# Group-normalised residual patch convolution with top-one expert routing

A Trainium2 kernel in raw Bass, and a series of changes to it. Each change is traced through the code, then its result is given.

The kernel treats 32 images as 8 groups of 4, with 100 patches of 10 by 10 pixels per group; of the 25 places per image and channel, the 16 that lie inside the image reach the output. The Vector engine normalises a group, sums its windows for the router and cuts windows into `WIND` (the scalar engine cuts those of group 0); the sync engine sends these through `windows_dram` into `XG`, whose partitions hold three vertical taps of 32 channels and a row of ones. The tensor engine multiplies the three bf16 parts of the expert weights by a one-hot matrix, chunk by chunk, which gives each patch its own weights in `WS`, and `conv` then accumulates three horizontal taps per patch in PSUM. `turn_lot` transposes each lot of five patches into `YT`, and `finish` applies ReLU, the routing probability and the residual. Every cross-engine order is a counted semaphore, and same-engine dependences on the Vector engine go through `chain` or another semaphore.

## The reference

~~~python
import numpy as np
import jax
import jax.numpy as jnp
def _softmax(x, axis=-1):
    return jax.nn.softmax(x, axis=axis)
def _gelu(x):
    return jax.nn.gelu(x, approximate=True)
def _silu(x):
    return jax.nn.silu(x)
def _sigmoid(x):
    return jax.nn.sigmoid(x)
def _layernorm(x, axis=-1, eps=1e-05):
    m = jnp.mean(x, axis=axis, keepdims=True)
    v = jnp.var(x, axis=axis, keepdims=True)
    return (x - m) / jnp.sqrt(v + eps)
def _scatter_add(tgt, idx, src, axis=0):
    return tgt.at[idx].add(src)
def _segment_sum(src, seg, n):
    return jax.ops.segment_sum(src, seg, n)
kernel_name = 'mk_conv_preact_d1_conv_nchw64_r2_faa51e'
def setup_inputs(seed: int=0):
    np.random.seed(seed)
    _w = jnp.asarray
    def _rec_inputs():
        import jax
        import jax.numpy as jnp
        _gk = jax.random.key(seed)
        x = 7.22e-05 + 1 * jax.random.normal(jax.random.fold_in(_gk, 1), (32, 32, 32, 32), jnp.float32)
        return x
    x = _rec_inputs()
    def _L0_conv_setup():
        import jax, jax.numpy as jnp
        import numpy as np
        PS = 8
        E = 8
        def patchify(x, ps):
            B, C, h, w = x.shape
            nv, nh = (h // ps, w // ps)
            xp = jnp.pad(x, ((0, 0), (0, 0), (1, 1), (1, 1)))
            k = ps + 2
            iv = jnp.arange(nv)[:, None] * ps + jnp.arange(k)[None, :]
            ih = jnp.arange(nh)[:, None] * ps + jnp.arange(k)[None, :]
            win = xp[:, :, iv[:, None, :, None], ih[None, :, None, :]]
            return win.reshape(B * nv * nh, C, k, k)
        def unpatchify(y, h, w, ps):
            y = y[:, :, 1:-1, 1:-1]
            nv, nh = (h // ps, w // ps)
            C = y.shape[1]
            p = y.reshape(-1, C, nv * nh, ps * ps)
            B = p.shape[0]
            p = p.transpose(0, 1, 3, 2)
            p = p.reshape(B, C, ps, ps, nv, nh)
            p = p.transpose(0, 1, 4, 2, 5, 3)
            return p.reshape(B, C, h, w)
        key = jax.random.key(seed)
        k1, k2, k3 = jax.random.split(key, 3)
        C = 32
        x = jax.random.normal(k1, (32, C, 32, 32), dtype=jnp.float32)
        Wg = jax.random.normal(k2, (C, E), dtype=jnp.float32) * 0.05
        bg = jnp.zeros((E,), dtype=jnp.float32)
        Wexp = jax.random.normal(k3, (E, C, C, 3, 3), dtype=jnp.float32) * 0.05
        bexp = jnp.zeros((E, C), dtype=jnp.float32)
        return {'x': x, 'Wg': Wg, 'bg': bg, 'Wexp': Wexp, 'bexp': bexp}
    _L0_conv_all = _L0_conv_setup()
    _L0_conv_in = {k: v for k, v in _L0_conv_all.items() if k in ('Wg', 'bg', 'Wexp', 'bexp')}
    del _L0_conv_all
    return {'x': x, 'L0_conv_Wg': _L0_conv_in['Wg'], 'L0_conv_bg': _L0_conv_in['bg'], 'L0_conv_Wexp': _L0_conv_in['Wexp'], 'L0_conv_bexp': _L0_conv_in['bexp']}
def reference(x, L0_conv_Wg, L0_conv_bg, L0_conv_Wexp, L0_conv_bexp):
    import jax
    import jax.numpy as jnp
    def _L0_conv_ref(x, Wg, bg, Wexp, bexp):
        import jax, jax.numpy as jnp
        import numpy as np
        PS = 8
        E = 8
        def patchify(x, ps):
            B, C, h, w = x.shape
            nv, nh = (h // ps, w // ps)
            xp = jnp.pad(x, ((0, 0), (0, 0), (1, 1), (1, 1)))
            k = ps + 2
            iv = jnp.arange(nv)[:, None] * ps + jnp.arange(k)[None, :]
            ih = jnp.arange(nh)[:, None] * ps + jnp.arange(k)[None, :]
            win = xp[:, :, iv[:, None, :, None], ih[None, :, None, :]]
            return win.reshape(B * nv * nh, C, k, k)
        def unpatchify(y, h, w, ps):
            y = y[:, :, 1:-1, 1:-1]
            nv, nh = (h // ps, w // ps)
            C = y.shape[1]
            p = y.reshape(-1, C, nv * nh, ps * ps)
            B = p.shape[0]
            p = p.transpose(0, 1, 3, 2)
            p = p.reshape(B, C, ps, ps, nv, nh)
            p = p.transpose(0, 1, 4, 2, 5, 3)
            return p.reshape(B, C, h, w)
        B, C, H, W = x.shape
        v_pad = PS - H % PS
        h_pad = PS - W % PS
        x = jnp.pad(x, ((0, 0), (0, 0), (0, v_pad), (0, h_pad)))
        h, w = (x.shape[2], x.shape[3])
        patched = patchify(x, PS)
        feat = patched.mean(axis=(2, 3))
        logits = feat @ Wg + bg
        probs = jax.nn.softmax(logits, axis=-1)
        routing = jax.nn.one_hot(jnp.argmax(logits, axis=-1), E, dtype=probs.dtype) * probs
        def expert(w_, b_):
            y = jax.lax.conv_general_dilated(patched, w_, (1, 1), 'SAME', dimension_numbers=('NCHW', 'OIHW', 'NCHW'))
            return jax.nn.relu(y + b_[None, :, None, None])
        outs = jax.vmap(expert)(Wexp, bexp)
        combined = jnp.einsum('ne,encij->ncij', routing, outs)
        y = unpatchify(combined, h, w, PS)
        return y[:, :, :H, :W]
    def _gn(v, G=32, eps=1e-05):
        B_, C_, H_, W_ = v.shape
        g = v.reshape(B_, G, C_ // G, H_, W_)
        m = jnp.mean(g, axis=(2, 3, 4), keepdims=True)
        s = jnp.var(g, axis=(2, 3, 4), keepdims=True)
        return ((g - m) / jnp.sqrt(s + eps)).reshape(v.shape)
    def _ln_c(v, eps=1e-06):
        m = jnp.mean(v, axis=1, keepdims=True)
        s = jnp.var(v, axis=1, keepdims=True)
        return (v - m) / jnp.sqrt(s + eps)
    def _ln_t(v, eps=1e-05):
        m = jnp.mean(v, axis=-1, keepdims=True)
        s = jnp.var(v, axis=-1, keepdims=True)
        return (v - m) / jnp.sqrt(s + eps)
    def _to_tokens(v):
        B_, C_, H_, W_ = v.shape
        return v.reshape(B_, C_, H_ * W_).transpose(0, 2, 1)
    def _from_tokens(t, like):
        B_, C_, H_, W_ = like.shape
        return t.transpose(0, 2, 1).reshape(B_, C_, H_, W_)
    x = x + _L0_conv_ref(_gn(x), L0_conv_Wg, L0_conv_bg, L0_conv_Wexp, L0_conv_bexp)
    return x
_drawn_inputs = setup_inputs
def setup_inputs(seed=0):
    import zlib
    import numpy as np
    out = dict(_drawn_inputs(seed))
    spreads = {'L0_conv_bg': (0.0, 0.1), 'L0_conv_bexp': (0.0, 0.8)}
    factors = {}
    for name, (base, spread) in spreads.items():
        noise = np.random.default_rng([zlib.crc32(name.encode()), seed]).standard_normal(out[name].shape)
        drawn = base * np.exp(spread * noise) if base else spread * noise
        out[name] = jnp.asarray(drawn.astype(out[name].dtype))
    for name, factor in factors.items():
        out[name] = (out[name] * factor).astype(out[name].dtype)
    return out
~~~

## The kernel

This version passes the check below.

~~~python
from contextlib import ExitStack
import concourse.bass as bass
from concourse import mybir
B, C, H, W = 32, 32, 32, 32
E, TAPS, PS = 8, 3, 8
NB = 5
NP = NB * NB
KEEP = H // PS
GI, GROUPS = 4, B // 4
GN = GI * NP
PIX = PS * PS
WIN = PS + 2
PITCH = NB * PS + 2
KROWS = PS * WIN
KC = TAPS * C + 1
KP = KC + 1
KW = 128
NW = TAPS * C
WG = C // 16
PARTS = 3
LOT, LOTS = NB, NP // NB
CH = 5
CHUNKS = [(t, min(CH, NW - t)) for t in range(0, NW, CH)]
NCH = len(CHUNKS)
NCB = 4
XB = 4
SQ = 32
HALF = H * W // 2
C_ID, C_BG, C_CODE, C_OWNED, C_OWN, C_SPAN, C_END = 0, 64, 72, 200, 400, 656, 912
ROUTING_AT = ({11: "logits", 14: "select"}, {1: "logits", 5: "select"})
CHUNKS_AT = ((15, 16, 17, 18, 19, 20, 21, 22, 23, 24), (6, 8, 10, 12, 14, 16, 17, 19, 21, 22))
EARLY = 2
PART_LOTS = ((0, EARLY), (EARLY, LOTS))
READS = 2 * GI
LATE_AT = {4: 2, 6: 3, 8: 4}
WARM_UP = (8, 4)
FULL_ROWS = KEEP * PS + 1
def group_order(g):
    has_next, steady = g + 1 < GROUPS, min(g, 1)
    chunks = [("chunk", c) for c in range(NCH)] if has_next else []
    order = []
    for n in range(NP):
        order.append(("conv", n))
        if n in ROUTING_AT[steady] and has_next:
            order.append((ROUTING_AT[steady][n],))
        if n in CHUNKS_AT[steady]:
            order += chunks[:2]
            chunks = chunks[2:]
    return order + chunks
def build(nc, x, gates, weights, consts, ones, out):
    fp32, bf16 = mybir.dt.float32, mybir.dt.bfloat16
    ALU, ACT, AX = mybir.AluOpType, mybir.ActivationFunctionType, mybir.AxisListType
    with ExitStack() as ctx:
        def sb(name, shape, dt=fp32):
            return ctx.enter_context(nc.sbuf_tensor(name, shape, dt))
        def bank(name, banks=1):
            return ctx.enter_context(nc.psum_tensor(name, [128, 512 * banks], fp32))
        def sem(name):
            return ctx.enter_context(nc.semaphore(name))
        XG = [sb(f"XG{u}", [128, GN, KROWS]) for u in range(2)]
        WS = [sb(f"WS{u}", [128, NW, GN]) for u in range(2)]
        XT = [sb(f"XT{i}", [128, H * W]) for i in range(XB)]
        XN = sb("XN", [128, PITCH * PITCH])
        WIND = sb("WIND", [128, NP * WIN * WIN])
        YT = sb("YT", [128, 2, NP * C])
        BLK = sb("BLK", [128, H * W])
        WPF = sb("WPF", [128, NW * KP + KW - KP], bf16)
        CONST = sb("CONST", [128, C_END])
        GATE = sb("GATE", [128, 2 * E * NP])
        STATS = sb("STATS", [128, 12])
        MV = sb("MV", [128, 2])
        VAR, LN, ROOT, RSTD, NEWT = (sb(n, [128, 1]) for n in ("VAR", "LN", "ROOT", "RSTD", "NEWT"))
        SUMS = sb("SUMS", [128, NP])
        ROWS = sb("ROWS", [128, PITCH, NB])
        SHARE = sb("SHARE", [128, 2 * E])
        LOGIT, LMINUS, LEXP, LCODE = (sb(n, [128, E]) for n in ("LOGIT", "LMINUS", "LEXP", "LCODE"))
        LMAX, LSUM, LPICK, PROB = (sb(n, [128, 1]) for n in ("LMAX", "LSUM", "LPICK", "PROB"))
        HOT = sb("HOT", [128, 128], bf16)
        HOTT = sb("HOTT", [128, GN], bf16)
        PTWO = sb("PTWO", [128, 2])
        PBM = [sb(f"PBM{i}", [128, KEEP * W]) for i in range(2)]
        def wide(co, kx):
            at = (co * TAPS + kx) * KP
            return WPF[:, at:at + KW]
        IDB = CONST[:].bitcast(bf16)[:, 2 * C_ID:2 * C_ID + 128]
        BG = CONST[0:GN, C_BG:C_BG + E]
        WROW = WG * TAPS * KP
        spare = XG[1][:].rearrange("p n k -> p (n k)")
        W0 = spare[:, 0:WROW]
        WPART = spare[:, 1024:1024 + PARTS * WROW // 2].bitcast(bf16).rearrange("p (t f) -> p t f", t=PARTS)
        conv_bank = [bank(f"conv_bank{i}") for i in range(NCB)]
        chunk_bank = [bank(f"chunk_bank{i}") for i in range(NCB)]
        windows_dram = [nc.dram_tensor(f"windows{u}", (GI * C * NP, WIN * WIN), fp32).ap() for u in range(2)]
        x_loaded = [sem(f"x_loaded{i}") for i in range(XB)]
        w_loaded, const_loaded, gate_loaded = sem("w_loaded"), sem("const_loaded"), sem("gate_loaded")
        half_loaded = [sem(f"half_loaded{h}") for h in range(2)]
        rest_ready, part_ready, wp_loaded = sem("rest_ready"), sem("part_ready"), sem("wp_loaded")
        wind_zeroed, pads_set, wp_zeroed = sem("wind_zeroed"), sem("pads_set"), sem("wp_zeroed")
        ones_set = [sem(f"ones_set{u}") for u in range(2)]
        chain = sem("chain")
        var_ready, ln_done, root_ready = sem("var_ready"), sem("ln_done"), sem("root_ready")
        normalised = sem("normalised")
        strip_ready, windows_written = sem("strip_ready"), sem("windows_written")
        share_ready = sem("share_ready")
        early_filled, late_filled = sem("early_filled"), sem("late_filled")
        part_loaded = [[sem(f"part_loaded{u}_{part}") for part in range(2)] for u in range(2)]
        logits_done = sem("logits_done")
        centred, exp_done = sem("centred"), sem("exp_done")
        onehot_ready, select_done, select_copied = sem("onehot_ready"), sem("select_done"), sem("select_copied")
        prob_ready, prob_done, prob_copied = sem("prob_ready"), sem("prob_done"), sem("prob_copied")
        chunk_done, chunk_copied, chunk_copied_dve = sem("chunk_done"), sem("chunk_copied"), sem("chunk_copied_dve")
        conv_done, lot_turned = sem("conv_done"), sem("lot_turned")
        out_ready, out_stored = sem("out_ready"), sem("out_stored")
        x_rows = x.rearrange("(g b) c h w -> g (b c) (h w)", b=GI)
        out_rows = out.rearrange("(g b) c h w -> g (b c) (h w)", b=GI)
        def middle_tap(u, lot):
            first, middle, third = (XG[u][ky * C:(ky + 1) * C].rearrange("p (b n) k -> p b n k", b=GI)
                                    [:, :, lot * LOT:(lot + 1) * LOT] for ky in range(TAPS))
            return [(middle[:, :, :, 0:KROWS - WIN], first[:, :, :, WIN:KROWS]),
                    (middle[:, :, :, KROWS - WIN:KROWS], third[:, :, :, KROWS - 2 * WIN:KROWS - WIN])]
        def copied(g, c):
            if g > 0:
                return chunk_copied, NCH // 2 + (g - 1) * NCH + c + 1
            return (chunk_copied_dve if c % 2 else chunk_copied), c // 2 + 1
        def x_arrived(g):
            return x_loaded[g % XB], 32 * (g // XB + (g % XB > 0))
        def writes_done(g):
            return 16 * KEEP * (g + 1)
        def weights_of(g, c):
            t, n = CHUNKS[c]
            return WS[g % 2][0:KC, t:t + n, :], chunk_bank[c % NCB][0:KC, 0:n * GN].rearrange("p (t n) -> p t n", n=GN)
        def window_copies():
            area, row = WIN * WIN, NP * WIN * WIN
            copies = [(bass.AP(WIND, KEEP * area, [[row, 128], [NB * area, KEEP], [WIN, WIN]]),
                       bass.AP(XN, KEEP * PS, [[PITCH * PITCH, 128], [PS * PITCH, KEEP], [PITCH, WIN]])),
                      (bass.AP(WIND, KEEP * NB * area, [[row, 128], [area, NB], [1, WIN]]),
                       bass.AP(XN, KEEP * PS * PITCH, [[PITCH * PITCH, 128], [PS, NB], [1, WIN]]))]
            copies += [(bass.AP(WIND, v * NB * area, [[row, 128], [area, KEEP], [WIN, WIN], [1, WIN]]),
                        bass.AP(XN, v * PS * PITCH, [[PITCH * PITCH, 128], [PS, KEEP], [PITCH, WIN], [1, WIN]]))
                       for v in range(KEEP)]
            return copies
        block = ctx.enter_context(nc.Block())
        @block.sync
        def _(sp):
            def load_x(g):
                for h in range(2):
                    half = slice(h * HALF, (h + 1) * HALF)
                    sp.dma_start(XT[g % XB][:, half], x_rows[g][:, half]
                                 ).then_inc(half_loaded[h] if g == 0 else x_loaded[g % XB], 16)
            def write_strip(g, v):
                u, last = g % 2, NP if v == KEEP - 1 else (v + 1) * NB
                if g > 1 and v == 0:
                    for part in range(2):
                        sp.wait_ge(part_loaded[u][part], 16 * READS * (g // 2))
                sp.wait_ge(strip_ready, g * KEEP + v + 1)
                sp.dma_start(windows_dram[u].rearrange("(p k) w -> p k w", k=NP)[:, v * NB:last, :],
                             WIND[:, v * NB * WIN * WIN:last * WIN * WIN].rearrange("p (k w) -> p k w", w=WIN * WIN)
                             ).then_inc(windows_written, 16)
            def write_windows(g):
                for v in range(KEEP):
                    write_strip(g, v)
            def read_patches(g):
                u = g % 2
                sp.wait_ge(windows_written, writes_done(g))
                for part, (lo, hi) in enumerate(PART_LOTS):
                    if g > 1:
                        sp.wait_ge(conv_done, LOTS * (g - 2) + hi)
                    for b in range(GI):
                        some = slice(b * NP + lo * LOT, b * NP + hi * LOT)
                        for ky in (0, 2):
                            sp.dma_start(XG[u][ky * C:(ky + 1) * C, some],
                                         windows_dram[u].rearrange("(n j) w -> j n w", j=C)
                                         [:, some, ky * WIN:ky * WIN + KROWS]
                                         ).then_inc(part_loaded[u][part], 16)
            def stores(g):
                for q in range(2):
                    sp.wait_ge(out_ready, g * 2 + q + 1)
                    sp.dma_start(out_rows[g][:, q * HALF:(q + 1) * HALF],
                                 XT[g % XB][:, q * HALF:(q + 1) * HALF]).then_inc(out_stored, 16)
            def spread(part):
                sp.wait_ge(part_ready, part + 1)
                if part == 0:
                    sp.wait_ge(wp_zeroed, 1)
                sp.dma_start(WPF[part * E:(part + 1) * E, 0:NW * KP],
                             WPART[:, part, :]).then_inc(wp_loaded, 16)
            def set_ones(u):
                sp.dma_start(XG[u][TAPS * C:KC].rearrange("p n k -> p (n k)"), ones).then_inc(ones_set[u], 16)
            load_x(0)
            set_ones(0)
            spread(0)
            load_x(1)
            spread(1)
            write_strip(0, 0)
            spread(2)
            for v in range(1, KEEP):
                write_strip(0, v)
            read_patches(0)
            load_x(2)
            write_windows(1)
            sp.wait_ge(wp_loaded, 16 * PARTS)
            set_ones(1)
            read_patches(1)
            load_x(3)
            for g in range(GROUPS):
                if g > 0:
                    stores(g - 1)
                if g > 0 and g + XB - 1 < GROUPS:
                    sp.wait_ge(out_stored, 32 * g)
                    load_x(g + XB - 1)
                if g + 2 < GROUPS:
                    write_windows(g + 2)
                    read_patches(g + 2)
            stores(GROUPS - 1)
            sp.wait_ge(out_stored, 32 * GROUPS)
        @block.gpsimd
        def _(pool):
            nc.gpsimd.memset(WPF[:].bitcast(fp32), 0.0).then_inc(wp_zeroed, 1)
            area = WIN * WIN
            edges = (bass.AP(WIND, KEEP * area, [[NP * area, 128], [NB * area, KEEP], [1, area]]),
                     WIND[:, KEEP * NB * area:NP * area])
            for part in range(PARTS - 1):
                pool.wait_ge(part_ready, part + 1)
                if part == 1:
                    pool.wait_ge(normalised, 1)
                nc.gpsimd.tensor_tensor(W0, W0, WPART[:, part, :], ALU.subtract).then_inc(rest_ready, 1)
                if part == 0:
                    for edge in edges:
                        nc.gpsimd.memset(edge, 0.0).then_inc(wind_zeroed, 1)
            pool.wait_ge(rest_ready, PARTS - 1)
            nc.gpsimd.tensor_copy(WPART[:, PARTS - 1, :], W0).then_inc(part_ready, 1)
        @block.vector
        def _(dve):
            steps = [0]
            def then_next(ins):
                steps[0] += 1
                ins.then_inc(chain, 1)
                dve.wait_ge(chain, steps[0])
            def statistics(g):
                if g > 0:
                    dve.wait_ge(*x_arrived(g))
                for h in range(2):
                    if g == 0:
                        dve.wait_ge(half_loaded[h], 16)
                    last = nc.vector.bn_stats(STATS[:, 6 * h:6 * h + 6], XT[g % XB][:, HALF * h:HALF * (h + 1)])
                then_next(last)
                then_next(nc.vector.bn_aggr(MV[:], STATS[:]))
                nc.vector.tensor_scalar(VAR[:], MV[:, 1:2], 1e-5, None, ALU.add).then_inc(var_ready, 1)
            def deviation(g):
                dve.wait_ge(root_ready, g + 1)
                then_next(nc.vector.scalar_tensor_tensor(NEWT[:], ROOT[:], ROOT[:], VAR[:], ALU.mult, ALU.mult))
                then_next(nc.vector.tensor_scalar(NEWT[:], NEWT[:], -0.5, 1.5, ALU.mult, ALU.add))
                then_next(nc.vector.tensor_tensor(RSTD[:], ROOT[:], NEWT[:], ALU.mult))
            def normalise(g):
                if g > 0:
                    dve.wait_ge(strip_ready, KEEP * g)
                inside = bass.AP(XN, PITCH + 1, [[PITCH * PITCH, 128], [PITCH, H], [1, W]])
                nc.vector.tensor_scalar(inside, XT[g % XB][:].rearrange("p (h w) -> p h w", w=W),
                                        MV[:, 0:1], RSTD[:],
                                        ALU.subtract, ALU.mult).then_inc(normalised, 1)
                dve.wait_ge(normalised, g + 1)
            def windows(g):
                dve.wait_ge(windows_written, writes_done(g - 1))
                copies = window_copies()
                for to, source in copies[:2]:
                    nc.vector.tensor_copy(to, source)
                for to, source in copies[2:]:
                    nc.vector.tensor_copy(to, source).then_inc(strip_ready, 1)
            def sums(g):
                then_next(nc.vector.tensor_reduce(
                    ROWS[:, 0:FULL_ROWS, :],
                    bass.AP(XN, 0, [[PITCH * PITCH, 128], [PITCH, FULL_ROWS], [PS, NB], [1, WIN]]), AX.X, ALU.add))
                then_next(nc.vector.tensor_reduce(
                    SUMS[:].rearrange("p (v h) -> p v h", v=NB),
                    bass.AP(ROWS, 0, [[PITCH * NB, 128], [PS * NB, NB], [1, NB], [NB, WIN]]), AX.X, ALU.add))
                product = BLK[:, 0:2 * E * NP].rearrange("p (e k) -> p e k", k=NP)
                then_next(nc.vector.tensor_tensor(product, bass.AP(SUMS, 0, [[NP, 128], [0, 2 * E], [1, NP]]),
                                                  GATE[:].rearrange("p (e k) -> p e k", k=NP), ALU.mult))
                nc.vector.tensor_reduce(SHARE[:], product, AX.X, ALU.add).then_inc(share_ready, 1)
            def routing(g):
                dve.wait_ge(logits_done, g + 1)
                then_next(nc.vector.scalar_tensor_tensor(LOGIT[0:GN], chunk_bank[0][0:GN, 0:E],
                                                         1.0 / (WIN * WIN), BG, ALU.mult, ALU.add))
                then_next(nc.vector.tensor_reduce(LMAX[0:GN], LOGIT[0:GN], AX.X, ALU.max))
                nc.vector.tensor_scalar(LMINUS[0:GN], LOGIT[0:GN], LMAX[0:GN], None,
                                        ALU.subtract).then_inc(centred, 1)
                dve.wait_ge(centred, g + 1)
                then_next(nc.vector.scalar_tensor_tensor(LCODE[0:GN], LMINUS[0:GN], 0.0,
                                                         CONST[0:GN, C_CODE:C_CODE + E], ALU.is_ge, ALU.mult))
                then_next(nc.vector.tensor_reduce(LPICK[0:GN], LCODE[0:GN], AX.X, ALU.min))
                nc.vector.tensor_scalar(HOT[0:GN], CONST[0:GN, C_CODE:C_CODE + 128], LPICK[0:GN], None, ALU.is_equal).then_inc(onehot_ready, 1)
                dve.wait_ge(exp_done, g + 1)
                nc.vector.reciprocal(PROB[0:GN], LSUM[0:GN]).then_inc(prob_ready, 1)
            def selection(g):
                dve.wait_ge(select_done, g + 1)
                nc.vector.tensor_copy(HOTT[:], chunk_bank[1][:, 0:GN]).then_inc(select_copied, 1)
            def probabilities(g):
                dve.wait_ge(prob_done, g + 1)
                nc.vector.tensor_copy(PTWO[:], chunk_bank[3][:, 0:2]).then_inc(prob_copied, 1)
            def prob_map(g):
                dve.wait_ge(prob_copied, g + 1)
                span = [CONST[:, C_SPAN + KEEP * W * i:C_SPAN + KEEP * W * (i + 1)] for i in range(2)]
                then_next(nc.vector.tensor_scalar(PBM[g % 2][:], span[0], PTWO[:, 0:1], None, ALU.mult))
                then_next(nc.vector.scalar_tensor_tensor(PBM[g % 2][:], span[1], PTWO[:, 1:2], PBM[g % 2][:],
                                                         ALU.mult, ALU.add))
            def early_lots(g):
                u = g % 2
                dve.wait_ge(part_loaded[u][0], 16 * READS * (g // 2 + 1))
                for lot in range(EARLY):
                    for to, source in middle_tap(u, lot):
                        last = nc.vector.tensor_copy(to, source)
                    last.then_inc(early_filled, 1)
            def turn_lot(g, lot):
                at = g * LOTS + lot
                dve.wait_ge(conv_done, at + 1)
                to = bass.AP(YT, lot * LOT * C, [[2 * NP * C, 128], [C, LOT], [NP * C, 2], [1, C]])
                nc.vector.transpose(to, conv_bank[at % NCB][:, 0:LOT * PIX].rearrange("p (n s q) -> p n s q", s=2, q=SQ)
                                    ).then_inc(lot_turned, 1)
            def finish(g):
                dve.wait_ge(lot_turned, (g + 1) * LOTS)
                blocks = bass.AP(YT, 0, [[2 * NP * C, 128], [NB, KEEP], [1, KEEP], [NP * C, 2], [NP, C]])
                then_next(nc.vector.transpose(
                    bass.AP(BLK, 0, [[H * W, 128], [PS * W, KEEP], [PS, KEEP], [W, PS], [1, PS]]), blocks))
                for v in range(KEEP):
                    prob = bass.AP(PBM[g % 2], v * W, [[KEEP * W, 128], [0, PS], [1, W]])
                    strip = BLK[:, v * PS * W:(v + 1) * PS * W].rearrange("p (i h) -> p i h", i=PS)
                    last = nc.vector.scalar_tensor_tensor(strip, strip, 0.0, prob, ALU.max, ALU.mult)
                then_next(last)
                for q in range(2):
                    rows = XT[g % XB][:, q * HALF:(q + 1) * HALF]
                    nc.vector.tensor_tensor(rows, BLK[:, q * HALF:(q + 1) * HALF], rows, ALU.add).then_inc(out_ready, 1)
            def first_chunk(c):
                dve.wait_ge(chunk_done, c + 1)
                to, source = weights_of(0, c)
                nc.vector.tensor_copy(to, source).then_inc(chunk_copied_dve, 1)
            for region in (XN[:], HOT[:], ROWS[:]):
                nc.vector.memset(region, 0.0).then_inc(pads_set, 1)
            statistics(0)
            deviation(0)
            dve.wait_ge(pads_set, 3)
            normalise(0)
            dve.wait_ge(gate_loaded, 16)
            sums(0)
            statistics(1)
            dve.wait_ge(const_loaded, 16)
            routing(0)
            selection(0)
            for c in range(1, NCH, 2):
                first_chunk(c)
            early_lots(0)
            probabilities(0)
            prob_map(0)
            deviation(1)
            normalise(1)
            sums(1)
            windows(1)
            for g in range(GROUPS):
                if g + 1 < GROUPS:
                    routing(g + 1)
                if g + 2 < GROUPS:
                    statistics(g + 2)
                if g + 1 < GROUPS:
                    selection(g + 1)
                    probabilities(g + 1)
                if g > 0:
                    finish(g - 1)
                if g + 1 < GROUPS:
                    prob_map(g + 1)
                turn_lot(g, 0)
                if g + 2 < GROUPS:
                    deviation(g + 2)
                    normalise(g + 2)
                    windows(g + 2)
                turn_lot(g, 1)
                if g + 2 < GROUPS:
                    sums(g + 2)
                turn_lot(g, 2)
                turn_lot(g, 3)
                if g + 1 < GROUPS:
                    early_lots(g + 1)
                turn_lot(g, 4)
            finish(GROUPS - 1)
        @block.scalar
        def _(act):
            def root(g):
                act.wait_ge(var_ready, g + 1)
                nc.scalar.activation(LN[:], VAR[:], ACT.Ln).then_inc(ln_done, 1)
                act.wait_ge(ln_done, g + 1)
                nc.scalar.activation(ROOT[:], LN[:], ACT.Exp, scale=-0.5).then_inc(root_ready, 1)
            def exponent(g):
                act.wait_ge(centred, g + 1)
                nc.scalar.activation(LEXP[0:GN], LMINUS[0:GN], ACT.Exp, accum_out=LSUM[0:GN]).then_inc(exp_done, 1)
            def chunk(g, c):
                act.wait_ge(chunk_done, g * NCH + c + 1)
                to, source = weights_of(g, c)
                nc.scalar.copy(to, source).then_inc(chunk_copied, 1)
            def late_lot(g, lot):
                act.wait_ge(part_loaded[g % 2][1], 16 * READS * (g // 2 + 1))
                for to, source in middle_tap(g % 2, lot):
                    last = nc.scalar.copy(to, source)
                last.then_inc(late_filled, 1)
            act.dma_start(W0, weights).then_inc(w_loaded, 16)
            nc.scalar.preload_act_table_set("natural_log_exp_and_others")
            act.dma_start(CONST[:], consts).then_inc(const_loaded, 16)
            act.dma_start(GATE[:], gates).then_inc(gate_loaded, 16)
            act.wait_ge(w_loaded, 16)
            nc.scalar.copy(WPART[:, 0, :], W0).then_inc(part_ready, 1)
            root(0)
            act.wait_ge(rest_ready, 1)
            nc.scalar.copy(WPART[:, 1, :], W0).then_inc(part_ready, 1)
            act.wait_ge(wind_zeroed, 2)
            act.wait_ge(normalised, 1)
            copies = window_copies()
            for to, source in copies[:2]:
                nc.scalar.copy(to, source)
            for to, source in copies[2:]:
                nc.scalar.copy(to, source).then_inc(strip_ready, 1)
            root(1)
            exponent(0)
            for c in range(0, NCH, 2):
                chunk(0, c)
            for g in range(GROUPS):
                for step in group_order(g):
                    if step[0] == "logits":
                        exponent(g + 1)
                        if g + 2 < GROUPS:
                            root(g + 2)
                    elif step[0] == "conv" and step[1] in LATE_AT:
                        late_lot(g, LATE_AT[step[1]])
                    elif step[0] == "chunk":
                        chunk(g + 1, step[1])
        @block.tensor
        def _(pe):
            def logits(g):
                pe.wait_ge(share_ready, g + 1)
                for i in range(2):
                    last = nc.tensor.matmul(chunk_bank[0][0:GN, 0:E],
                                            CONST[:, C_OWNED + GN * i:C_OWNED + GN * (i + 1)],
                                            SHARE[:, E * i:E * (i + 1)], start=i == 0, stop=i == 1)
                last.then_inc(logits_done, 1)
            def select(g):
                pe.wait_ge(onehot_ready, g + 1)
                nc.tensor.matmul(chunk_bank[1][:, 0:GN], HOT[0:GN, :], IDB[0:GN, 0:GN],
                                 start=True, stop=True).then_inc(select_done, 1)
            def probabilities(g):
                pe.wait_ge(prob_ready, g + 1)
                if g > 0:
                    pe.wait_ge(prob_copied, g)
                for i in range(2):
                    last = nc.tensor.matmul(chunk_bank[3][:, i:i + 1],
                                            CONST[0:GN, C_OWN + 128 * i:C_OWN + 128 * (i + 1)],
                                            PROB[0:GN], start=True, stop=True)
                last.then_inc(prob_done, 1)
            def chunk(g, c):
                t, n = CHUNKS[c]
                if c == 0:
                    pe.wait_ge(select_copied, g + 1)
                if c == 3 and g > 0:
                    pe.wait_ge(prob_copied, g + 1)
                if c >= NCB:
                    pe.wait_ge(*copied(g, c - NCB))
                for j in range(n):
                    kx, co = divmod(t + j, C)
                    last = nc.tensor.matmul(chunk_bank[c % NCB][:, j * GN:(j + 1) * GN],
                                            wide(co, kx), HOTT[:], start=True, stop=True)
                last.then_inc(chunk_done, 1)
            def conv(g, n):
                at = g * LOTS + n // LOT
                for kx in range(TAPS):
                    for b in range(GI):
                        patch = b * NP + n
                        o = conv_bank[at % NCB][b * C:(b + 1) * C, n % LOT * PIX:(n % LOT + 1) * PIX]
                        taps = bass.AP(XG[g % 2], patch * KROWS + kx, [[GN * KROWS, KC], [WIN, PS], [1, PS]])
                        last = nc.tensor.matmul(o, WS[g % 2][0:KC, kx * C:(kx + 1) * C, patch], taps,
                                                start=kx == 0, stop=kx == TAPS - 1)
                return last
            def warm_up(times):
                wide = CONST[:].bitcast(bf16)
                for _ in range(times):
                    nc.tensor.matmul(conv_bank[NCB - 1][:], wide[:, 0:128], wide[:, 0:512], start=True, stop=True)
            pe.wait_ge(const_loaded, 16)
            pe.wait_ge(normalised, 1)
            warm_up(WARM_UP[0])
            logits(0)
            warm_up(WARM_UP[1])
            select(0)
            pe.wait_ge(wp_loaded, 16 * PARTS)
            for c in range(NCH):
                chunk(0, c)
            for g in range(GROUPS):
                for c in (NCH - 2, NCH - 1):
                    pe.wait_ge(*copied(g, c))
                if g == 0:
                    probabilities(0)
                if g < 2:
                    pe.wait_ge(ones_set[g], 16)
                for step in group_order(g):
                    if step[0] == "conv":
                        n = step[1]
                        at = g * LOTS + n // LOT
                        if n % LOT == 0 and n < EARLY * LOT:
                            pe.wait_ge(early_filled, g * EARLY + n // LOT + 1)
                        if n % LOT == 0 and n >= EARLY * LOT:
                            pe.wait_ge(late_filled, g * (LOTS - EARLY) + (n // LOT - EARLY + 1))
                        if n % LOT == 0 and at >= NCB:
                            pe.wait_ge(lot_turned, at - NCB + 1)
                        last = conv(g, n)
                        if n % LOT == LOT - 1:
                            last.then_inc(conv_done, 1)
                    elif step[0] == "logits":
                        logits(g + 1)
                    elif step[0] == "select":
                        select(g + 1)
                        probabilities(g + 1)
                    else:
                        chunk(g + 1, step[1])
def constants(bg):
    import numpy as np
    c = np.zeros((128, C_END), np.float32)
    one = np.float32(1.0).view(np.uint32) >> 16
    c[:, C_ID:C_ID + 64] = (np.eye(128) * one).astype(np.uint16).view(np.float32)
    c[:, C_BG:C_BG + E] = bg
    for b in range(GI):
        for ch in range(C):
            p, first = b * C + ch, NP * ch // C
            for i in range(2):
                if first + i < NP:
                    c[b * NP + first + i, C_OWN + 128 * i + p] = 1.0
                    c[p, C_OWNED + GN * i + b * NP + first + i] = 1.0
                for v in range(KEEP):
                    for h in range(KEEP):
                        own = (NP * ch + NB * v + h) // C == first + i
                        at = C_SPAN + KEEP * W * i + v * W + h * PS
                        c[p, at:at + PS] = float(own)
    c[:, C_CODE:C_CODE + 128] = 1.0
    for part in range(PARTS):
        c[:, C_CODE + part * E:C_CODE + (part + 1) * E] = np.arange(E) - E
    return c
def gate_layout(wg):
    import numpy as np
    m = NP * np.arange(C)[:, None] + np.arange(NP)[None, :]
    second = m // C - m[:, :1] // C
    rows = np.transpose(wg[m % C], (0, 2, 1))
    out = np.stack([np.where((second == i)[:, None, :], rows, np.float32(0)) for i in range(2)], 1)
    return np.ascontiguousarray(np.tile(out.reshape(C, 2 * E * NP), (GI, 1)), np.float32)
def weight_layout(wexp, bexp):
    import numpy as np
    out = np.zeros((E, C, TAPS, KP), np.float32)
    out[:, :, :, 0:TAPS * C] = np.transpose(wexp, (0, 1, 4, 3, 2)).reshape(E, C, TAPS, TAPS * C)
    out[:, :, 0, TAPS * C] = bexp
    return out.reshape(E * C // WG, WG * TAPS * KP)
def kernel(x, L0_conv_Wg, L0_conv_bg, L0_conv_Wexp, L0_conv_bexp):
    import numpy as np
    import concourse.bacc as bacc
    from concourse.bass_utils import run_bass_kernel_spmd
    nc = bacc.Bacc("TRN2", target_bir_lowering=False, num_devices=1)
    given = {"x": x, "gates": gate_layout(np.asarray(L0_conv_Wg)),
             "weights": weight_layout(np.asarray(L0_conv_Wexp), np.asarray(L0_conv_bexp))}
    arrays = {name: np.ascontiguousarray(a) for name, a in given.items()}
    arrays["consts"] = constants(np.asarray(L0_conv_bg))
    arrays["ones"] = np.ones((1, GN * KROWS), np.float32)
    args = [nc.dram_tensor(name, a.shape, mybir.dt.from_np(a.dtype), kind="ExternalInput").ap()
            for name, a in arrays.items()]
    out = nc.dram_tensor("out", (B, C, H, W), mybir.dt.float32, kind="ExternalOutput").ap()
    build(nc, *args, out)
    result = run_bass_kernel_spmd(nc, [arrays], core_ids=[0])
    return result.results[0]["out"]
~~~

## The check

Each version is built for the chip and then run in the instruction-level simulator with its race detector on. The run must end, and the outputs must be finite and agree with the reference within bounds. A version can fail by a data race (a PSUM bank conflict among them), a semaphore race, a deadlock, NaN or inf, wrong values, a read of memory that it has not written, or a refusal by the build. The simulator fills memory that was never written with NaN and refuses most reads of bytes that still belong to an earlier tile.

## Change 1, to the kernel above

~~~diff
--- before.py
+++ after.py
@@ -100,7 +100,7 @@
         chain = sem("chain")
         var_ready, ln_done, root_ready = sem("var_ready"), sem("ln_done"), sem("root_ready")
         normalised = sem("normalised")
-        strip_ready, windows_written = sem("strip_ready"), sem("windows_written")
+        strip_ready, windows_ready, windows_written = sem("strip_ready"), sem("windows_ready"), sem("windows_written")
         share_ready = sem("share_ready")
         early_filled, late_filled = sem("early_filled"), sem("late_filled")
         part_loaded = [[sem(f"part_loaded{u}_{part}") for part in range(2)] for u in range(2)]
@@ -123,9 +123,11 @@
                 return chunk_copied, NCH // 2 + (g - 1) * NCH + c + 1
             return (chunk_copied_dve if c % 2 else chunk_copied), c // 2 + 1
         def x_arrived(g):
-            return x_loaded[g % XB], 32 * (g // XB + (g % XB > 0))
+            return x_loaded[g % XB], 16 * (g // XB + (g % XB > 0))
+        def windows_copied(g):
+            return (windows_ready, g) if g > 0 else (strip_ready, KEEP)
         def writes_done(g):
-            return 16 * KEEP * (g + 1)
+            return 16 * (KEEP + g)
         def weights_of(g, c):
             t, n = CHUNKS[c]
             return WS[g % 2][0:KC, t:t + n, :], chunk_bank[c % NCB][0:KC, 0:n * GN].rearrange("p (t n) -> p t n", n=GN)
@@ -143,22 +145,21 @@
         @block.sync
         def _(sp):
             def load_x(g):
-                for h in range(2):
-                    half = slice(h * HALF, (h + 1) * HALF)
-                    sp.dma_start(XT[g % XB][:, half], x_rows[g][:, half]
-                                 ).then_inc(half_loaded[h] if g == 0 else x_loaded[g % XB], 16)
-            def write_strip(g, v):
-                u, last = g % 2, NP if v == KEEP - 1 else (v + 1) * NB
-                if g > 1 and v == 0:
+                sp.dma_start(XT[g % XB][:], x_rows[g]).then_inc(x_loaded[g % XB], 16)
+            def write_windows(g):
+                u = g % 2
+                sp.wait_ge(*windows_copied(g))
+                if g > 1:
                     for part in range(2):
                         sp.wait_ge(part_loaded[u][part], 16 * READS * (g // 2))
-                sp.wait_ge(strip_ready, g * KEEP + v + 1)
-                sp.dma_start(windows_dram[u].rearrange("(p k) w -> p k w", k=NP)[:, v * NB:last, :],
+                sp.dma_start(windows_dram[u].rearrange("(p k) w -> p (k w)", k=NP), WIND[:]
+                             ).then_inc(windows_written, 16)
+            def write_strip(v):
+                last = NP if v == KEEP - 1 else (v + 1) * NB
+                sp.wait_ge(strip_ready, v + 1)
+                sp.dma_start(windows_dram[0].rearrange("(p k) w -> p k w", k=NP)[:, v * NB:last, :],
                              WIND[:, v * NB * WIN * WIN:last * WIN * WIN].rearrange("p (k w) -> p k w", w=WIN * WIN)
                              ).then_inc(windows_written, 16)
-            def write_windows(g):
-                for v in range(KEEP):
-                    write_strip(g, v)
             def read_patches(g):
                 u = g % 2
                 sp.wait_ge(windows_written, writes_done(g))
@@ -185,15 +186,17 @@
                              WPART[:, part, :]).then_inc(wp_loaded, 16)
             def set_ones(u):
                 sp.dma_start(XG[u][TAPS * C:KC].rearrange("p n k -> p (n k)"), ones).then_inc(ones_set[u], 16)
-            load_x(0)
+            for h in range(2):
+                sp.dma_start(XT[0][:, h * HALF:(h + 1) * HALF],
+                             x_rows[0][:, h * HALF:(h + 1) * HALF]).then_inc(half_loaded[h], 16)
             set_ones(0)
             spread(0)
             load_x(1)
             spread(1)
-            write_strip(0, 0)
+            write_strip(0)
             spread(2)
             for v in range(1, KEEP):
-                write_strip(0, v)
+                write_strip(v)
             read_patches(0)
             load_x(2)
             write_windows(1)
@@ -252,7 +255,7 @@
                 then_next(nc.vector.tensor_tensor(RSTD[:], ROOT[:], NEWT[:], ALU.mult))
             def normalise(g):
                 if g > 0:
-                    dve.wait_ge(strip_ready, KEEP * g)
+                    dve.wait_ge(*windows_copied(g - 1))
                 inside = bass.AP(XN, PITCH + 1, [[PITCH * PITCH, 128], [PITCH, H], [1, W]])
                 nc.vector.tensor_scalar(inside, XT[g % XB][:].rearrange("p (h w) -> p h w", w=W),
                                         MV[:, 0:1], RSTD[:],
@@ -260,11 +263,9 @@
                 dve.wait_ge(normalised, g + 1)
             def windows(g):
                 dve.wait_ge(windows_written, writes_done(g - 1))
-                copies = window_copies()
-                for to, source in copies[:2]:
-                    nc.vector.tensor_copy(to, source)
-                for to, source in copies[2:]:
-                    nc.vector.tensor_copy(to, source).then_inc(strip_ready, 1)
+                for to, source in window_copies():
+                    last = nc.vector.tensor_copy(to, source)
+                last.then_inc(windows_ready, 1)
             def sums(g):
                 then_next(nc.vector.tensor_reduce(
                     ROWS[:, 0:FULL_ROWS, :],
@@ -399,9 +400,9 @@
                     last = nc.scalar.copy(to, source)
                 last.then_inc(late_filled, 1)
             act.dma_start(W0, weights).then_inc(w_loaded, 16)
-            nc.scalar.preload_act_table_set("natural_log_exp_and_others")
             act.dma_start(CONST[:], consts).then_inc(const_loaded, 16)
             act.dma_start(GATE[:], gates).then_inc(gate_loaded, 16)
+            nc.scalar.preload_act_table_set("natural_log_exp_and_others")
             act.wait_ge(w_loaded, 16)
             nc.scalar.copy(WPART[:, 0, :], W0).then_inc(part_ready, 1)
             root(0)
~~~

The change loads each later image group with one DMA, writes each later group's windows with one DMA signalled by the new `windows_ready`, and moves the activation-table preload. Two things are to be checked: whether the thresholds of `x_arrived` and `writes_done` equal the increments that `x_loaded` and `windows_written` receive, and whether `windows_ready` orders all copies in `windows` before the DMA and the next `normalise`.

`load_x` issues one DMA per group with `.then_inc(x_loaded[g % XB], 16)`; group 0 arrives on `half_loaded` instead. Slot 1 stands at 16 after group 1 and 32 after group 5, and `x_arrived` asks 16 * (0 + 1) and 16 * (1 + 1). Slot 0 gets its first 16 from group 4, and 16 * (1 + 0) asks that. `windows_written` receives four strips of 16 for group 0 and 16 per later group, which is `16 * (KEEP + g)`: 64, 80, up to 176. `windows` waits `writes_done(g - 1)`, so no later group's increment fills a count early.

In `windows` six disjoint copies run on the Vector engine and the sixth raises `windows_ready`. The Trainium skill (PSUM — Partial Sum Buffer) calls that queue strict FIFO with updates fired on completion, so a count of g means groups 1 to g are copied. `write_windows(g)` waits for g, and `normalise(g)` for g - 1.

`windows_copied(0)` asks `strip_ready` for 4, and the scalar engine's four strip copies supply 4. No line asks for more. The table preload still precedes the first `nc.scalar.copy`.

Verdict: it passes the check.

Result: the version passed the check.

## Change 2, to the kernel above

~~~diff
--- before.py
+++ after.py
@@ -28,10 +28,12 @@
 HALF = H * W // 2
 C_ID, C_BG, C_CODE, C_OWNED, C_OWN, C_SPAN, C_END = 0, 64, 72, 200, 400, 656, 912
 ROUTING_AT = ({11: "logits", 14: "select"}, {1: "logits", 5: "select"})
-CHUNKS_AT = ((15, 16, 17, 18, 19, 20, 21, 22, 23, 24), (6, 8, 10, 12, 14, 16, 17, 19, 21, 22))
+CHUNKS_AT = ((14, 17, 19, 22, 24), (7, 12, 14, 17, 19))
+BURST = NCB
 EARLY = 2
 PART_LOTS = ((0, EARLY), (EARLY, LOTS))
 READS = 2 * GI
+PAIRED = (3, 4)
 LATE_AT = {4: 2, 6: 3, 8: 4}
 WARM_UP = (8, 4)
 FULL_ROWS = KEEP * PS + 1
@@ -58,7 +60,7 @@
         def sem(name):
             return ctx.enter_context(nc.semaphore(name))
         XG = [sb(f"XG{u}", [128, GN, KROWS]) for u in range(2)]
-        WS = [sb(f"WS{u}", [128, NW, GN]) for u in range(2)]
+        WS = [sb(f"WS{u}", [128, 2, NW, GN // 2]) for u in range(2)]
         XT = [sb(f"XT{i}", [128, H * W]) for i in range(XB)]
         XN = sb("XN", [128, PITCH * PITCH])
         WIND = sb("WIND", [128, NP * WIN * WIN])
@@ -128,7 +130,12 @@
             return 16 * KEEP * (g + 1)
         def weights_of(g, c):
             t, n = CHUNKS[c]
-            return WS[g % 2][0:KC, t:t + n, :], chunk_bank[c % NCB][0:KC, 0:n * GN].rearrange("p (t n) -> p t n", n=GN)
+            return (WS[g % 2][0:KC, :, t:t + n, :].rearrange("p i t j -> p t i j"),
+                    chunk_bank[c % NCB][0:KC, 0:n * GN].rearrange("p (t i j) -> p t i j", i=2, j=GN // 2))
+        def weights_at(g, kx, b, n, images):
+            half = GN // 2
+            at = b % 2 * NW * half + kx * half + b // 2 * NP + n
+            return bass.AP(WS[g % 2], at, [[NW * GN, KC], [TAPS * half, images * C]])
         def window_copies():
             area, row = WIN * WIN, NP * WIN * WIN
             copies = [(bass.AP(WIND, KEEP * area, [[row, 128], [NB * area, KEEP], [WIN, WIN]]),
@@ -313,8 +320,16 @@
                 at = g * LOTS + lot
                 dve.wait_ge(conv_done, at + 1)
                 to = bass.AP(YT, lot * LOT * C, [[2 * NP * C, 128], [C, LOT], [NP * C, 2], [1, C]])
-                nc.vector.transpose(to, conv_bank[at % NCB][:, 0:LOT * PIX].rearrange("p (n s q) -> p n s q", s=2, q=SQ)
-                                    ).then_inc(lot_turned, 1)
+                then_next(nc.vector.transpose(to, conv_bank[at % NCB][:, 0:LOT * PIX].rearrange("p (n s q) -> p n s q", s=2, q=SQ)
+                                    ))
+                for b in range(1, GI, 2):
+                    some = slice(b * C, (b + 1) * C)
+                    pairs = len(PAIRED)
+                    to = YT[some, :, (lot * LOT + PAIRED[0]) * C:(lot * LOT + PAIRED[0] + pairs) * C
+                            ].rearrange("p s (n c) -> p n s c", c=C)
+                    last = nc.vector.transpose(to, conv_bank[at % NCB][some, LOT * PIX:(LOT + pairs) * PIX]
+                                               .rearrange("p (n s q) -> p n s q", s=2, q=SQ))
+                last.then_inc(lot_turned, 1)
             def finish(g):
                 dve.wait_ge(lot_turned, (g + 1) * LOTS)
                 blocks = bass.AP(YT, 0, [[2 * NP * C, 128], [NB, KEEP], [1, KEEP], [NP * C, 2], [NP, C]])
@@ -459,18 +474,27 @@
                 if c >= NCB:
                     pe.wait_ge(*copied(g, c - NCB))
                 for j in range(n):
-                    kx, co = divmod(t + j, C)
+                    co, kx = divmod(t + j, TAPS)
                     last = nc.tensor.matmul(chunk_bank[c % NCB][:, j * GN:(j + 1) * GN],
                                             wide(co, kx), HOTT[:], start=True, stop=True)
                 last.then_inc(chunk_done, 1)
             def conv(g, n):
                 at = g * LOTS + n // LOT
+                paired = n % LOT in PAIRED
                 for kx in range(TAPS):
-                    for b in range(GI):
+                    for half in range(2 if paired else 0):
+                        first = 2 * half * NP + n
+                        here = n % LOT * PIX
+                        across = (LOT + PAIRED.index(n % LOT)) * PIX - here
+                        o = bass.AP(conv_bank[at % NCB], half * 2 * C * 512 + here, [[512, 2 * C], [across, 2], [1, PIX]])
+                        taps = bass.AP(XG[g % 2], first * KROWS + kx,
+                                       [[GN * KROWS, KC], [NP * KROWS, 2], [WIN, PS], [1, PS]])
+                        last = nc.tensor.matmul(o, weights_at(g, kx, 2 * half, n, 2), taps, start=kx == 0, stop=kx == TAPS - 1)
+                    for b in range(0 if paired else GI):
                         patch = b * NP + n
                         o = conv_bank[at % NCB][b * C:(b + 1) * C, n % LOT * PIX:(n % LOT + 1) * PIX]
                         taps = bass.AP(XG[g % 2], patch * KROWS + kx, [[GN * KROWS, KC], [WIN, PS], [1, PS]])
-                        last = nc.tensor.matmul(o, WS[g % 2][0:KC, kx * C:(kx + 1) * C, patch], taps,
+                        last = nc.tensor.matmul(o, weights_at(g, kx, b, n, 1), taps,
                                                 start=kx == 0, stop=kx == TAPS - 1)
                 return last
             def warm_up(times):
@@ -517,7 +541,8 @@
     import numpy as np
     c = np.zeros((128, C_END), np.float32)
     one = np.float32(1.0).view(np.uint32) >> 16
-    c[:, C_ID:C_ID + 64] = (np.eye(128) * one).astype(np.uint16).view(np.float32)
+    order = np.arange(GN).reshape(GI // 2, 2, NP).transpose(1, 0, 2).reshape(-1)
+    c[0:GN, C_ID:C_ID + GN // 2] = np.ascontiguousarray(np.eye(GN)[:, order] * one, np.uint16).view(np.float32)
     c[:, C_BG:C_BG + E] = bg
     for b in range(GI):
         for ch in range(C):
~~~

The change pairs images in one matmul for patches listed in `PAIRED`, reorders `WS` and the identity columns to suit, and moves the chunk positions. Two things are to be checked: whether `weights_of`, `weights_at` and the permuted `IDB` agree on each image's place in `WS`, and whether `turn_lot` takes every odd image's paired result from the `conv_bank` columns where `conv` put it.

`weights_of` moves bank column 50i + j of a slot to place (i, slot, j) of `WS`. That column comes from the same column of `HOTT`, which `select` forms through `IDB`; column 50i + 25a + n picks row `order[m]` = (2a + i) * 25 + n, image b = 2a + i. `weights_at` starts at 4800 * (b % 2) + 50 * kx + 25 * (b // 2) + n and steps 150, three slots, which fits `divmod(t + j, TAPS)`. After 32 steps it has moved 4800, exactly one i, so 64 columns are an even image and then its odd neighbour.

A paired matmul writes 64 partitions and two blocks: even pixels at column 192 or 256, odd pixels 128 further, at 320 or 384. Odd weights own the upper 32 partitions, so odd image b lies at partition 32b, columns 320 to 447. `turn_lot` reads exactly these into patches 3 and 4, after `then_next` has waited for the full transpose. `lot_turned` rises on the last transpose of a strict FIFO queue.

Five positions place ten chunks, and `return order + chunks` appends ten, identically for both engines.

Verdict: it passes the check.

Result: the version passed the check.

## Change 3, on top of change 2

~~~diff
--- before.py
+++ after.py
@@ -46,8 +46,8 @@
         if n in ROUTING_AT[steady] and has_next:
             order.append((ROUTING_AT[steady][n],))
         if n in CHUNKS_AT[steady]:
-            order += chunks[:2]
-            chunks = chunks[2:]
+            order += chunks[:BURST]
+            chunks = chunks[BURST:]
     return order + chunks
 def build(nc, x, gates, weights, consts, ones, out):
     fp32, bf16 = mybir.dt.float32, mybir.dt.bfloat16
@@ -60,7 +60,7 @@
         def sem(name):
             return ctx.enter_context(nc.semaphore(name))
         XG = [sb(f"XG{u}", [128, GN, KROWS]) for u in range(2)]
-        WS = [sb(f"WS{u}", [128, 2, NW, GN // 2]) for u in range(2)]
+        WS = [sb(f"WS{u}", [128, NW, GN]) for u in range(2)]
         XT = [sb(f"XT{i}", [128, H * W]) for i in range(XB)]
         XN = sb("XN", [128, PITCH * PITCH])
         WIND = sb("WIND", [128, NP * WIN * WIN])
@@ -130,12 +130,7 @@
             return 16 * KEEP * (g + 1)
         def weights_of(g, c):
             t, n = CHUNKS[c]
-            return (WS[g % 2][0:KC, :, t:t + n, :].rearrange("p i t j -> p t i j"),
-                    chunk_bank[c % NCB][0:KC, 0:n * GN].rearrange("p (t i j) -> p t i j", i=2, j=GN // 2))
-        def weights_at(g, kx, b, n, images):
-            half = GN // 2
-            at = b % 2 * NW * half + kx * half + b // 2 * NP + n
-            return bass.AP(WS[g % 2], at, [[NW * GN, KC], [TAPS * half, images * C]])
+            return WS[g % 2][0:KC, t:t + n, :], chunk_bank[c % NCB][0:KC, 0:n * GN].rearrange("p (t n) -> p t n", n=GN)
         def window_copies():
             area, row = WIN * WIN, NP * WIN * WIN
             copies = [(bass.AP(WIND, KEEP * area, [[row, 128], [NB * area, KEEP], [WIN, WIN]]),
@@ -235,6 +230,12 @@
                         nc.gpsimd.memset(edge, 0.0).then_inc(wind_zeroed, 1)
             pool.wait_ge(rest_ready, PARTS - 1)
             nc.gpsimd.tensor_copy(WPART[:, PARTS - 1, :], W0).then_inc(part_ready, 1)
+            for g in range(1, GROUPS):
+                pool.wait_ge(part_loaded[g % 2][0], 16 * READS * (g // 2 + 1))
+                for lot in range(EARLY):
+                    for to, source in middle_tap(g % 2, lot):
+                        last = nc.gpsimd.tensor_copy(to, source)
+                    last.then_inc(early_filled, 1)
         @block.vector
         def _(dve):
             steps = [0]
@@ -320,8 +321,8 @@
                 at = g * LOTS + lot
                 dve.wait_ge(conv_done, at + 1)
                 to = bass.AP(YT, lot * LOT * C, [[2 * NP * C, 128], [C, LOT], [NP * C, 2], [1, C]])
-                then_next(nc.vector.transpose(to, conv_bank[at % NCB][:, 0:LOT * PIX].rearrange("p (n s q) -> p n s q", s=2, q=SQ)
-                                    ))
+                nc.vector.transpose(to, conv_bank[at % NCB][:, 0:LOT * PIX].rearrange("p (n s q) -> p n s q", s=2, q=SQ)
+                                    )
                 for b in range(1, GI, 2):
                     some = slice(b * C, (b + 1) * C)
                     pairs = len(PAIRED)
@@ -390,8 +391,6 @@
                     sums(g + 2)
                 turn_lot(g, 2)
                 turn_lot(g, 3)
-                if g + 1 < GROUPS:
-                    early_lots(g + 1)
                 turn_lot(g, 4)
             finish(GROUPS - 1)
         @block.scalar
@@ -474,7 +473,7 @@
                 if c >= NCB:
                     pe.wait_ge(*copied(g, c - NCB))
                 for j in range(n):
-                    co, kx = divmod(t + j, TAPS)
+                    kx, co = divmod(t + j, C)
                     last = nc.tensor.matmul(chunk_bank[c % NCB][:, j * GN:(j + 1) * GN],
                                             wide(co, kx), HOTT[:], start=True, stop=True)
                 last.then_inc(chunk_done, 1)
@@ -482,6 +481,9 @@
                 at = g * LOTS + n // LOT
                 paired = n % LOT in PAIRED
                 for kx in range(TAPS):
+                    if n == 0 and kx > 0:
+                        for c in range(((kx + 1) * C - 1) // CH - 1, ((kx + 1) * C - 1) // CH + 1):
+                            pe.wait_ge(*copied(g, c))
                     for half in range(2 if paired else 0):
                         first = 2 * half * NP + n
                         here = n % LOT * PIX
@@ -489,12 +491,13 @@
                         o = bass.AP(conv_bank[at % NCB], half * 2 * C * 512 + here, [[512, 2 * C], [across, 2], [1, PIX]])
                         taps = bass.AP(XG[g % 2], first * KROWS + kx,
                                        [[GN * KROWS, KC], [NP * KROWS, 2], [WIN, PS], [1, PS]])
-                        last = nc.tensor.matmul(o, weights_at(g, kx, 2 * half, n, 2), taps, start=kx == 0, stop=kx == TAPS - 1)
+                        two = bass.AP(WS[g % 2], kx * C * GN + first, [[NW * GN, KC], [NP, 2], [GN, C]])
+                        last = nc.tensor.matmul(o, two, taps, start=kx == 0, stop=kx == TAPS - 1)
                     for b in range(0 if paired else GI):
                         patch = b * NP + n
                         o = conv_bank[at % NCB][b * C:(b + 1) * C, n % LOT * PIX:(n % LOT + 1) * PIX]
                         taps = bass.AP(XG[g % 2], patch * KROWS + kx, [[GN * KROWS, KC], [WIN, PS], [1, PS]])
-                        last = nc.tensor.matmul(o, weights_at(g, kx, b, n, 1), taps,
+                        last = nc.tensor.matmul(o, WS[g % 2][0:KC, kx * C:(kx + 1) * C, patch], taps,
                                                 start=kx == 0, stop=kx == TAPS - 1)
                 return last
             def warm_up(times):
@@ -511,7 +514,8 @@
             for c in range(NCH):
                 chunk(0, c)
             for g in range(GROUPS):
-                for c in (NCH - 2, NCH - 1):
+                first_done = (C - 1) // CH
+                for c in (first_done - 1, first_done) if g > 0 else (NCH - 2, NCH - 1):
                     pe.wait_ge(*copied(g, c))
                 if g == 0:
                     probabilities(0)
@@ -541,8 +545,7 @@
     import numpy as np
     c = np.zeros((128, C_END), np.float32)
     one = np.float32(1.0).view(np.uint32) >> 16
-    order = np.arange(GN).reshape(GI // 2, 2, NP).transpose(1, 0, 2).reshape(-1)
-    c[0:GN, C_ID:C_ID + GN // 2] = np.ascontiguousarray(np.eye(GN)[:, order] * one, np.uint16).view(np.float32)
+    c[:, C_ID:C_ID + 64] = (np.eye(128) * one).astype(np.uint16).view(np.float32)
     c[:, C_BG:C_BG + E] = bg
     for b in range(GI):
         for ch in range(C):
~~~

The change restores the old `WS` layout, issues chunks in bursts, moves later early lots to GpSimd, splits the weight waits by `kx`, and drops a chain wait in `turn_lot`. Two things are to be checked: whether the two overlapping transposes into `YT` are ordered without that wait, and whether the `copied` waits cover every chunk whose `WS` slots each `kx` of `conv` reads.

The first transpose of `turn_lot` writes patches 0 to 4 of a lot on 128 partitions of `YT`; the next writes patches 3 and 4 on partitions 32 to 63, with no semaphore between them. The overlap is left unordered, a fault that only a run can meet.

With `divmod(t + j, C)` tap 0 of `conv` reads slots 0 to 31, tap 1 ends at slot 63 and tap 2 at 95. These lie in chunks 31 // 5 = 6, 12 and 19. The waits name chunks 5 and 6, 11 and 12, 18 and 19, and the scalar engine copies later groups in chunk order, so every slot read is covered.

What decides is `two = bass.AP(WS[g % 2], kx * C * GN + first, [[NW * GN, KC], [NP, 2], [GN, C]])`. Behind the partition dimension stand step 25 with count 2 and step 100 with count 32. A matmul's stationary operand may have one free dimension. These two merge only if the outer step is 32 * 100 = 3200, and it is 25. `conv(0, 3)` is the first paired patch, so the build refuses the matmul there, before any transpose is simulated.

Verdict: the build refuses it.

Result: the version was refused by the build.

~~~text
AssertionError: matmul: the stationary operand (lhsT) lowers to [[9600, 97], [25, 2], [100, 32]], which must be a [K, M] pattern with exactly one free dimension (got 3 dims including the partition dim); slice or rearrange lhsT so its free dims merge (the compiler back end: "RHS AP can only have one free dimension")
  line 592, in kernel: build(nc, *args, out)
  line 445, in build: @block.tensor
  line 534, in _: last = conv(g, n)
  line 495, in conv: last = nc.tensor.matmul(o, two, taps, start=kx == 0, stop=kx == TAPS - 1)
~~~

## Change 4, on top of change 2

~~~diff
--- before.py
+++ after.py
@@ -46,8 +46,8 @@
         if n in ROUTING_AT[steady] and has_next:
             order.append((ROUTING_AT[steady][n],))
         if n in CHUNKS_AT[steady]:
-            order += chunks[:2]
-            chunks = chunks[2:]
+            order += chunks[:BURST]
+            chunks = chunks[BURST:]
     return order + chunks
 def build(nc, x, gates, weights, consts, ones, out):
     fp32, bf16 = mybir.dt.float32, mybir.dt.bfloat16
@@ -474,7 +474,7 @@
                 if c >= NCB:
                     pe.wait_ge(*copied(g, c - NCB))
                 for j in range(n):
-                    co, kx = divmod(t + j, TAPS)
+                    kx, co = divmod(t + j, C)
                     last = nc.tensor.matmul(chunk_bank[c % NCB][:, j * GN:(j + 1) * GN],
                                             wide(co, kx), HOTT[:], start=True, stop=True)
                 last.then_inc(chunk_done, 1)
~~~

The change issues chunks in bursts of `BURST` and makes `chunk` derive `kx` and `co` with `divmod(t + j, C)`. Two things are to be checked: whether the slot order that `chunk` writes into `WS` is the one that `weights_at` steps through, and whether each `chunk_bank` in a burst is copied out before it is written again, with the tensor and scalar engines following one order.

`weights_of` stores slot s = t + j in order, and `divmod(t + j, C)` now fills slot s with kx = s // 32 and co = s % 32. `weights_at` starts at `kx * half` and steps `TAPS * half`, 150 elements or three slots, so it takes channel co of tap kx from slot 3 * co + kx. For tap 0, channel 1 reads slot 3, which holds channel 3 of tap 0; channel 11 reads slot 33, which holds channel 1 of tap 1. Only slots 0 and 95 agree. The bias sits in the tap 0 blocks, now slots 0 to 31: channels 0 to 9 add three biases, channel 10 adds two, and channels 11 to 31 add none.

Five positions with four chunks each place all 20. Chunk c from 4 on waits `copied(g, c - NCB)`, the copy of the same bank in the burst before. The scalar engine walks the same `group_order`, so both engines meet the chunks in one order and each bank is emptied before reuse.

The program ends with finite output and ordered accesses, but `conv` multiplies patches by misplaced weights, so the values are wrong.

Verdict: it gives wrong values.

Result: the version gave wrong values.

~~~text
output 0 (32, 32, 32, 32): relative error 9.061e-02 (under 2e-2 is asked for); farthest at (25, 25, 30, 26): -0.003576934337615967 for -0.6610327959060669
~~~

## Change 5, on top of change 2

~~~diff
--- before.py
+++ after.py
@@ -46,8 +46,8 @@
         if n in ROUTING_AT[steady] and has_next:
             order.append((ROUTING_AT[steady][n],))
         if n in CHUNKS_AT[steady]:
-            order += chunks[:2]
-            chunks = chunks[2:]
+            order += chunks[:BURST]
+            chunks = chunks[BURST:]
     return order + chunks
 def build(nc, x, gates, weights, consts, ones, out):
     fp32, bf16 = mybir.dt.float32, mybir.dt.bfloat16
@@ -235,6 +235,12 @@
                         nc.gpsimd.memset(edge, 0.0).then_inc(wind_zeroed, 1)
             pool.wait_ge(rest_ready, PARTS - 1)
             nc.gpsimd.tensor_copy(WPART[:, PARTS - 1, :], W0).then_inc(part_ready, 1)
+            for g in range(1, GROUPS):
+                pool.wait_ge(part_loaded[g % 2][0], 16 * READS * (g // 2 + 1))
+                for lot in range(EARLY):
+                    for to, source in middle_tap(g % 2, lot):
+                        last = nc.gpsimd.tensor_copy(to, source)
+                    last.then_inc(early_filled, 1)
         @block.vector
         def _(dve):
             steps = [0]
@@ -390,8 +396,6 @@
                     sums(g + 2)
                 turn_lot(g, 2)
                 turn_lot(g, 3)
-                if g + 1 < GROUPS:
-                    early_lots(g + 1)
                 turn_lot(g, 4)
             finish(GROUPS - 1)
         @block.scalar
~~~

The change issues chunks in bursts of `BURST` and moves the early middle-tap copies of groups 1 onward from the vector engine to GpSimd. Two things are to be checked: whether `early_filled` and `part_loaded` order the GpSimd writes to `XG` against the patch loads and `conv` reads of the right group, and whether the bursts leave the waits on `copied`, `prob_copied` and `chunk_done` satisfiable.

`early_lots(0)` raises `early_filled` twice, and the GpSimd loop twice per group from 1 to 7. Group g owns counts 2g + 1 and 2g + 2, exactly `g * EARLY + n // LOT + 1`. GpSimd cannot come before group 0: `part_loaded[1][0]` follows `windows_written` at `writes_done(1)`, hence `windows(1)`, which stands behind `early_lots(0)` and the chain waits of `prob_map(0)`.

From group 2 on, part 0 is read only after `conv_done` reaches 5(g - 2) + 2, so `conv` has left both lots; the next reads into that buffer wait for 5g + 2, past the copies. The increment sits on a lot's second copy. The Trainium skill (GPSIMD Engine Reference) has each core take instructions in turn and completion need all eight, so the first copy is covered.

Five bursts of four place all 20 chunks. Chunk c waits for copy c - 4, from the previous burst, and the scalar engine follows the same `group_order`. The first burst, at 14 or 7, follows `select`, at 14 or 5. Chunk 3's `prob_copied` comes from the Vector engine's `probabilities(g + 1)`, which awaits no chunk.

Verdict: it passes the check.

Result: the version passed the check.

## Change 6, to the kernel above

~~~diff
--- before.py
+++ after.py
@@ -220,8 +220,6 @@
                      WIND[:, KEEP * NB * area:NP * area])
             for part in range(PARTS - 1):
                 pool.wait_ge(part_ready, part + 1)
-                if part == 1:
-                    pool.wait_ge(normalised, 1)
                 nc.gpsimd.tensor_tensor(W0, W0, WPART[:, part, :], ALU.subtract).then_inc(rest_ready, 1)
                 if part == 0:
                     for edge in edges:
~~~

The change removes GpSimd's wait on `normalised` before the second subtraction of a weight part from `W0`. Two things are to be checked: whether `part_ready` and `rest_ready` alone order that subtraction against the scalar engine's copy from `W0` into `WPART[:, 1, :]`, and whether no access to `XG[1]`, where `W0` and `WPART` lie, relied on the removed wait for its order.

The scalar engine copies `W0` into `WPART[:, 0, :]` and raises `part_ready` to 1. GpSimd waits for 1, subtracts, and raises `rest_ready` to 1. The scalar engine waits for that, copies `W0` into `WPART[:, 1, :]` and raises `part_ready` to 2. GpSimd's second pass waits `part_ready` at 2, so the scalar engine's read of `W0` is complete before the subtraction overwrites it, and the first subtraction is complete too. The remainder then goes to `WPART[:, PARTS - 1, :]` behind `rest_ready` at 2 and raises `part_ready` to 3. Both semaphores alone close this chain.

`normalised` is raised by the Vector engine after it writes `XN`, which GpSimd never touches. In `XG[1]`, `W0` is filled under `w_loaded`, and each `spread(part)` waits `part_ready` at part + 1. `set_ones(1)` and `read_patches(1)` come behind `sp.wait_ge(wp_loaded, 16 * PARTS)`, and the middle-tap copies of group 1 behind `part_loaded`. None of them counts on the subtraction following the normalisation. The scalar and tensor engines keep their own waits on `normalised`, so every access stays ordered.

Verdict: it passes the check.

Result: the version passed the check.

## Change 7, on top of change 5

~~~diff
--- before.py
+++ after.py
@@ -326,8 +326,8 @@
                 at = g * LOTS + lot
                 dve.wait_ge(conv_done, at + 1)
                 to = bass.AP(YT, lot * LOT * C, [[2 * NP * C, 128], [C, LOT], [NP * C, 2], [1, C]])
-                then_next(nc.vector.transpose(to, conv_bank[at % NCB][:, 0:LOT * PIX].rearrange("p (n s q) -> p n s q", s=2, q=SQ)
-                                    ))
+                nc.vector.transpose(to, conv_bank[at % NCB][:, 0:LOT * PIX].rearrange("p (n s q) -> p n s q", s=2, q=SQ)
+                                    )
                 for b in range(1, GI, 2):
                     some = slice(b * C, (b + 1) * C)
                     pairs = len(PAIRED)
~~~

The change removes the `then_next` wait between the full transpose in `turn_lot` and the odd-image transposes that overwrite part of its output. Two things are to be checked: whether the overlapping writes to `YT` land in program order without a semaphore between them, and whether `lot_turned`, incremented by the last transpose alone, covers the full transpose for `finish` and for the reuse of `conv_bank`.

The full transpose of `turn_lot(0, 0)` waits `conv_done` at 1 and writes five patches, two halves and 32 channels on all 128 partitions of `YT`. The next instruction, for image 1, writes patches 3 and 4 on partitions 32 to 63: 2 * 2 * 32 = 128 elements per partition that the first also writes. The last `chain` wait before them belongs to `prob_map(1)` and covers only what precedes the full transpose. That transpose now raises no semaphore, and the image 1 transpose waits for none, so the two writes to `YT` overlap without synchronisation. The race detector reports this pair.

`lot_turned` rises once per lot, on image 3's transpose at the end of a strict FIFO queue, so `finish` and the reuse of `conv_bank` do come after all three transposes. That leaves the order among the transposes undefended.

A chip would not be harmed: by the model in the Trainium skill (VectorE: DVE Perf Modes), an output starting in another quadrant, here 1 after 0, holds the instruction until every earlier Vector instruction has finished. Only the check's rule is broken, and it is a data race.

Verdict: it fails with a data race.

Result: the version failed with a data race.

~~~text
RaceCondition: Single-core race (core 0)
WRITE(YT) without proper synchronization with prior op WRITE(YT) which is DVE instruction #74, but this WRITE is only synchronized with DVE instructions through #73.
Prior Instruction I-528 : DVE StreamTranspose wait:S[conv_done]>=1 out=[dt.float32@YT_set:[[1600, 128], [32, 5], [800, 2], [1, 32]]] in=[dt.float32@conv_bank0_set:[[512, 128], [1, 320]]] 
Current Instruction I-529 : DVE StreamTranspose out=[dt.float32@YT_set+51296:[[1600, 32], [32, 2], [800, 2], [1, 32]]] in=[dt.float32@conv_bank0_set+16704:[[512, 32], [1, 128]]] 
Prior Instruction Traceback:
  File
~~~
